# A change to a kernel

A Trainium2 kernel in raw Bass. Each change is traced through the code before it is run; then its result is given, and at the end why.

## The inputs

From the reference program:

~~~python
kernel_name = 'mk_gnn_preln_d4_gnn_r32_cd4fd2'
~~~

The reference program's inputs, by name, type and shape:

~~~text
x: float32 [3125, 64]
src: int32 [53125]
dst: int32 [53125]
edge_attr_64: float32 [53125, 64]
edge_weight: float32 [53125]
L1_gnn_W: float32 [64, 64]
L1_gnn_b: float32 [64]
L2_gnn_W_self: float32 [64, 64]
L2_gnn_W_neigh: float32 [64, 64]
L3_gnn_msg_W1: float32 [192, 128]
L3_gnn_msg_b1: float32 [128]
L3_gnn_msg_W2: float32 [128, 64]
L3_gnn_msg_b2: float32 [64]
L3_gnn_node_W1: float32 [128, 128]
L3_gnn_node_b1: float32 [128]
L3_gnn_node_W2: float32 [128, 64]
L3_gnn_node_b2: float32 [64]
L3_gnn_ln_scale: float32 [64]
L3_gnn_ln_offset: float32 [64]
~~~

## The kernel

This version passes the check below. Parts that the changes do not touch are left out, as marked.

~~~python
from contextlib import ExitStack
import concourse.bass as bass
from concourse import mybir
F32 = mybir.dt.float32
F16 = mybir.dt.float16
BF16 = mybir.dt.bfloat16
I32 = mybir.dt.int32
ALU = mybir.AluOpType
ACT = mybir.ActivationFunctionType
AX = mybir.AxisListType
N = 3125
E = 53125
D = 64
HID = 128
P = 128
NC = -(-N // P)
NPAD = NC * P
LASTN = N - (NC - 1) * P
T = -(-E // P)
FULL = E // P
TAIL = E - FULL * P
G = 4
Q = 4
IT = T // (G * Q)
ROUNDS = -(-NC // 4)
LAST_GROUP = T // G - 1
LAST_EDGES = E - LAST_GROUP * G * P
EPS = 1e-5
W = 128
assert T == G * Q * IT
B = 16
NB = -(-N // B)
WIDE = NB * B
KB = 4
BC = P // B
LASTB = NB - (NC - 1) * BC
KC, KG = 20, 5
LOW = 2048.0
THR = 208
def build(nc, x, src, dst, edge_attr, edge_weight, w1, b1, w2s, w2n, mw1, mb1, mw2, mb2,
          nw1, nb1, nw2, nb2, ln_scale, ln_offset, out):
    with ExitStack() as ctx:
        def sb(name, shape, dt=F32):
            return ctx.enter_context(nc.sbuf_tensor(name, shape, dt))
        def sem(name):
            return ctx.enter_context(nc.semaphore(name))
        table = nc.dram_tensor("table", [NPAD, D], F32, kind="Internal").ap()
        pr_table = nc.dram_tensor("pr_table", [NPAD + W, HID], F32, kind="Internal").ap()
        drel_flat = nc.dram_tensor("drel_flat", [T * P], F32, kind="Internal").ap()
        A = sb("A", [P, NC, WIDE], F16)
        a_words = A[:, :, :].rearrange("p s d -> p (s d)").bitcast(F32)
        carved = {"prep": 0, "l3": 0}
        def carve(phase, n):
            at = carved[phase]
            carved[phase] = at + n
            assert at + n <= NC * WIDE // 2
            return a_words[:, at:at + n]
        raw_dst, raw_src, raw_w = (carve("prep", 4 * P) for _ in range(3))
        raw_dst, raw_src = raw_dst.bitcast(I32), raw_src.bitcast(I32)
        src_lo, src_hi, dst_lo, dst_hi = (carve("prep", 4 * P).bitcast(I32) for _ in range(4))
        drel_t, src_t, dst_t, key_r_t, key_l_t = (carve("prep", 4 * P) for _ in range(5))
        below = carve("prep", 4 * THR)
        starts = carve("prep", THR)
        starts_i = carve("prep", THR).bitcast(I32)
        w_res = carve("prep", 4 * P)
        drel = sb("drel", [P, 4 * P])
        src_i = sb("src_i", [P, 4 * P], I32)
        wcol = sb("wcol", [P, 4 * P])
        base_row = sb("base_row", [1, T], I32)
        first_row = sb("first_row", [1, THR], I32)
        ident = sb("ident", [P, P])
        iota_row = sb("iota_row", [P, P])
        iota_p = sb("iota_p", [P, 1])
        iota_l = sb("iota_l", [P, P], F16)
        iota_r = sb("iota_r", [P, NC * B], F16)
        block_key = sb("block_key", [P, NC * BC])
        chunk_start = sb("chunk_start", [P, NC])
        ones = sb("ones", [P, 1])
        ones_row = sb("ones_row", [1, P])
        neg_half = sb("neg_half", [P, NC])
        join = sb("join", [P, D])
        w1_sb = sb("w1_sb", [D, D])
        w2_cat = sb("w2_cat", [D, 2 * D])
        w2_t = sb("w2_t", [2 * D, D])
        mw1_r = sb("mw1_r", [D, HID])
        b1_bc = sb("b1_bc", [P, D])
        xs = sb("xs", [P, NC, D])
        cur = sb("cur", [P, NC, D])
        pair = sb("pair", [P, NC * 2 * D])
        acc_mem = sb("acc_mem", [P, NPAD + W])
# ... lines 91 to 98 left out
        idx = sb("idx", [P, Q, G], I32)
        key_r, key_l, dst_c = (pair[:, k * 4 * P:(k + 1) * 4 * P] for k in range(3))
        total = pair[:, NC * D:2 * NC * D].rearrange("p (c d) -> p c d", d=D)
        hop = pair[:, 0:NC * D].rearrange("p (c d) -> p c d", d=D)
        rows1 = pair[:, 0:Q * G * D].rearrange("p (q j d) -> p q j d", q=Q, j=G)
        onehot1 = pair[:, Q * G * D:Q * G * (D + W)].rearrange("p (q j w) -> p q j w", q=Q, j=G)
        turn1 = pair[0:D, Q * G * (D + W):Q * G * (D + W) + P]
        h_nb = pair[:, :].rearrange("p (c d) -> p c d", d=2 * D)
        hs = h_nb[:, :, 0:D]
        nb = h_nb[:, :, D:2 * D]
        acc_h = acc_mem[:, :].bitcast(F16)
        hot_r = acc_h[:, 0:2 * KB * NC * B].rearrange("p (b k v) -> p b k v", b=2, k=KB)
        hot_l = acc_h[:, 2 * KB * NC * B:2 * KB * (NC * B + P)].rearrange("p (b k v) -> p b k v", b=2, k=KB)
        w_parts = acc_mem[:, :].bitcast(BF16)[:, 2 * KB * (NC * B + P):2 * KB * (NC * B + P) + 4 * P * 4].rearrange("p (t v) -> p t v", v=4)
        half = NC * 2 * D
        x_parts = [m.bitcast(F16)[:, 0:half].rearrange("p (s k d) -> p s k d", k=2, d=D)
                   for m in (acc_mem[:, 0:half // 2], pair[:, 0:half // 2])]
        sums_t = acc_mem[:, half // 2:half // 2 + 2 * 4 * P].rearrange("p (r e) -> p r e", r=2)
        ln_tmp = acc_mem[:, 0:NC * D].rearrange("p (c d) -> p c d", d=D)
        acc_t = acc_mem[0:D, :]
        hot_d = cur[:, :, :].rearrange("p c d -> p (c d)").bitcast(F16)[:, 0:KG * 4 * P].rearrange("p (g k v) -> p g k v", g=KG, k=4)
        X = carve("l3", Q * G * 2 * D).rearrange("p (q j d) -> p q j d", q=Q, j=G)
        onehot3 = carve("l3", Q * G * W).rearrange("p (q j w) -> p q j w", q=Q, j=G)
        onehot_t = carve("l3", Q * G * P).rearrange("p (q e) -> p q e", q=Q)
        drel_bc = carve("l3", Q * G * P).rearrange("p (q e) -> p q e", q=Q)
        prw = carve("l3", Q * G * HID).rearrange("p (q j h) -> p q j h", q=Q, j=G)
        x_t = carve("l3", 2 * G * P).rearrange("p (r e) -> p r e", r=2)
        hid_t = carve("l3", 2 * G * P).rearrange("p (r e) -> p r e", r=2)
        msg = carve("l3", 2 * G * D).rearrange("p (r j d) -> p r j d", r=2, j=G)
        pr_sb = carve("l3", NC * HID).rearrange("p (c h) -> p c h", h=HID)
        h_t = carve("l3", NPAD)[0:D, :]
        y1_t = carve("l3", 2 * 4 * P).rearrange("p (r e) -> p r e", r=2)
        mw1_se = carve("l3", HID)
        mb1_sb = carve("l3", 1)
        mw2_sb = carve("l3", D)
        mb2_row = carve("l3", G * D)[0:1, :]
        nw1_h = carve("l3", HID)[0:D, :]
        nw1_a = carve("l3", HID)[0:D, :]
        nb1_sb = carve("l3", 1)
        nw2_sb = carve("l3", D)
        nb2_bc = carve("l3", D)
        scale_bc = carve("l3", D)
        offset_bc = carve("l3", D)
        turn2_ring = acc_mem[:, 0:2 * 4 * P].rearrange("p (r e) -> p r e", r=2)
        scratch = a_words[:, NC * WIDE // 2 - NC * D:NC * WIDE // 2].rearrange("p (c d) -> p c d", d=D)
        big = ctx.enter_context(nc.psum_tensor("big", [P, 4, 512], F32))
        seg = ctx.enter_context(nc.psum_tensor("seg", [P, 4, 512], F32))
        big_nodes = big[:, :, :].rearrange("p a b -> p (a b)")[:, 0:NC * D].rearrange("p (c d) -> p c d", d=D)
        banks = [big[:, b, :] for b in range(4)] + [seg[:, b, :] for b in range(4)]
        ld_edges, ld_x, ld_w, ld_base, ld_l3 = sem("ld_edges"), sem("ld_x"), sem("ld_w"), sem("ld_base"), sem("ld_l3")
        fills = sem("fills")
        pads = sem("pads")
        drel_stored = sem("drel_stored")
        hots_ready = [sem(f"hots_ready{b}") for b in range(2)]
        block_built = [sem(f"block_built{b}") for b in range(2)]
        block_kept = [sem(f"block_kept{b}") for b in range(2)]
        hot_d_ready = [sem(f"hot_d_ready{g}") for g in range(KG)]
        hot_d_used = [sem(f"hot_d_used{g}") for g in range(KG)]
        gathered = [sem(f"gathered{q}") for q in range(Q)]
        idx_ready = [sem(f"idx_ready{q}") for q in range(Q)]
        onehot_ready = [sem(f"onehot_ready{q}") for q in range(Q)]
        seg_done = [sem(f"seg_done{q}") for q in range(Q)]
        edges_loaded = [sem(f"edges_loaded{q}") for q in range(Q)]
        drel_loaded = [sem(f"drel_loaded{q}") for q in range(Q)]
        prw_loaded = [sem(f"prw_loaded{q}") for q in range(Q)]
        onehot_t_ready = [sem(f"onehot_t_ready{q}") for q in range(Q)]
        transposed = [sem(f"transposed{r}") for r in range(2)]
        x_t_ready = [sem(f"x_t_ready{r}") for r in range(2)]
# ... lines 167 to 178 left out
        def ev(name):
            if name not in events:
                events[name] = sem(name)
            return events[name]
        def round_nodes(n, k):
            return big[:, (n * ROUNDS + k) % 4, 0:4 * D].rearrange("p (c d) -> p c d", d=D)
        def load_nodes(eng, row, at, n, top):
            _, v = nc.values_load_multi_w_load_instructions(
                row[0:1, bass.ds(at, n)], engines=[eng.engine], min_val=0, max_val=top,
                skip_runtime_bounds_check_because="node or tile numbers, bounded where they were made")
            return v
        block = ctx.enter_context(nc.Block())
        @block.sync
        def _(sp):
            sp.wait_ge(pads, 4)
            for raw, flat in ((raw_dst, dst), (raw_src, src), (raw_w, edge_weight)):
                raw = raw.rearrange("p (c e) -> p c e", e=P)
# ... lines 196 to 200 left out
            sp.dma_start(base_row[:, 0:FULL], dst[0:FULL * P].rearrange("(a t e) -> a t e", a=1, e=P)[:, :, 0],
                         allow_slow_non_contiguous=True).then_inc(ld_base, 16)
            sp.dma_start(base_row[:, FULL:T], dst[FULL * P:FULL * P + 1].rearrange("(a t) -> a t", a=1)).then_inc(ld_base, 16)
            for a, b in ((w1_sb[:, :], w1), (w2_cat[:, 0:D], w2s), (w2_cat[:, D:2 * D], w2n),
# ... lines 205 to 212 left out
            sp.wait_ge(table_ready, 1)
            sp.dma_start(table.rearrange("(c p) d -> p c d", p=P), cur[:, :, :]).then_inc(table_stored, 16)
            sp.wait_ge(ev("adjacency_over"), 1)
            for a, b in ((mw1_se[0:D, :], mw1[0:D, :]), (mw1_se[D:2 * D, :], mw1[2 * D:3 * D, :]),
# ... lines 217 to 222 left out
                         (mb2_row[:, 2 * D:3 * D], mb2.rearrange("(a d) -> a d", a=1)), (mb2_row[:, 3 * D:4 * D], mb2.rearrange("(a d) -> a d", a=1))):
                sp.dma_start(a, b).then_inc(ld_l3, 16)
            sp.wait_ge(table_ready, 2)
            sp.dma_start(table.rearrange("(c p) d -> p c d", p=P), hs).then_inc(table_stored, 16)
# ... lines 227 to 231 left out
            def l3_loads(it, q, base, edges):
                sp.wait_ge(seg_done[q], 1 + IT + it)
                if edges == G * P:
                    sp.dma_start(X[:, q, :, D:2 * D],
                                 edge_attr[bass.ds(base * P, G * P), :].rearrange("(j e) d -> e j d", e=P)).then_inc(edges_loaded[q], 16)
                else:
                    whole = edges // P
# ... lines 239 to 241 left out
                    sp.dma_start(X[0:edges - whole * P, q, whole, D:2 * D],
                                 edge_attr[(base + whole) * P:E, :]).then_inc(edges_loaded[q], 16)
                sp.dma_start(drel_bc[:, q, :], drel_flat[bass.ds(base * P, G * P)].partition_broadcast(P)).then_inc(drel_loaded[q], 16)
                nodes = load_nodes(sp, base_row, base, G, N - 1)
                for j in range(G):
                    sp.dma_start(prw[:, q, j, :], pr_table[bass.ds(nodes[j], W), :]).then_inc(prw_loaded[q], 16)
            with sp.Fori(0, IT - 1) as it:
                for q in range(Q):
                    l3_loads(it, q, it * (Q * G) + q * G, G * P)
            for q in range(Q):
                l3_loads(IT - 1, q, (IT - 1) * Q * G + q * G, G * P if q < Q - 1 else LAST_EDGES)
            sp.wait_ge(ev("out_ready"), 1)
            sp.dma_start(out[0:(NC - 1) * P, :].rearrange("(c p) d -> p c d", p=P), xs[:, 0:NC - 1, :]).then_inc(ev("out_stored"), 16)
            sp.dma_start(out[(NC - 1) * P:N, :], xs[0:LASTN, NC - 1, :]).then_inc(ev("out_stored"), 16)
            sp.wait_ge(ev("out_stored"), 32)
        @block.gpsimd
        def _(pool):
            pool.memset(raw_dst[:, 3 * P:4 * P], 1000000).then_inc(pads, 1)
            pool.memset(raw_src[:, 3 * P:4 * P], 0).then_inc(pads, 1)
            pool.memset(raw_w[:, 3 * P:4 * P], 0.0).then_inc(pads, 1)
            pool.memset(xs[:, NC - 1, :], 0.0).then_inc(pads, 1)
            pool.memset(ident[:, :], 0.0).then_inc(pool_chain, 1)
            pool.wait_ge(pool_chain, 1)
            pool.affine_select(out=ident[:, :], in_=ident[:, :], compare_op=ALU.not_equal, fill=1.0,
                               base=0, pattern=[[-1, P]], channel_multiplier=1).then_inc(fills, 1)
            for tile, pattern, per_partition in (
                    (iota_row[:, :], [[1, P]], 0), (iota_p[:, :], [[1, 1]], 1), (iota_l[:, :], [[1, P]], 0),
                    (iota_r[:, :], [[1, NC * B]], 0), (block_key[:, :], [[P, NC * BC]], 0), (chunk_start[:, :], [[P, NC]], 0),
                    (starts, [[B, THR]], 0)):
                pool.iota(tile, pattern, base=0, channel_multiplier=per_partition,
                          allow_small_or_imprecise_dtypes=True).then_inc(fills, 1)
            pool.memset(ones[:, :], 1.0)
            pool.memset(neg_half[:, :], -0.5)
            pool.memset(ones_row[:, :], 1.0).then_inc(fills, 1)
            def powers(k):
                pool.wait_ge(rstd_in, k)
                pool.tensor_tensor(st_b[:, :], st_a[:, :], neg_half[:, :], ALU.pow).then_inc(rstd_out, 1)
            def gathers(g, rows):
                pool.wait_ge(table_stored, 16 * (g + 1))
                with pool.Fori(0, IT) as it:
                    for q in range(Q):
                        pool.wait_ge(idx_ready[q], g * IT + it + 1)
                        pool.wait_ge(seg_done[q], 1 + g * IT + it)
                        pool.sem_inc(waits_carried, 1)
                        for j in range(G):
                            pool.indirect_dma_start(
                                out=rows[:, q, j, 0:D], out_offset=None, in_=table,
                                in_offset=bass.IndirectOffsetOnAxis(ap=idx[:, q, j:j + 1], axis=0)).then_inc(gathered[q], 16)
            pool.wait_ge(fills, 9)
            powers(1)
            powers(2)
            powers(3)
            powers(4)
            gathers(0, rows1)
            powers(5)
            powers(6)
            gathers(1, X)
            powers(7)
        def copy_idx(act, g, it, q):
            act.wait_ge(seg_done[q], 1 + g * IT + it)
            nc.scalar.copy(idx[:, q, :], src_i[:, bass.ds(it * (Q * G) + q * G, G)]).then_inc(idx_ready[q], 1)
        @block.scalar
        def _(act):
# ... lines 305 to 309 left out
            def keep_blocks(c, blocks):
                for j in range(blocks):
                    b = j % 2
                    act.wait_ge(block_built[b], c * (BC // 2) + j // 2 + 2)
                    nc.scalar.copy(A[:, :, bass.ds(c * P + j * B, B)],
                                   big[:, b, 0:NC * B].rearrange("p (s d) -> p s d", d=B)).then_inc(block_kept[b], 1)
            with act.Fori(0, NC - 1) as c:
                keep_blocks(c, BC)
            keep_blocks(NC - 1, LASTB)
            def copy_sums(n):
                for k in range(ROUNDS):
                    cols = min(4 * P, WIDE - 4 * k * P)
                    act.wait_ge(ev("sums_ps"), n * ROUNDS + k + 1)
                    if n * ROUNDS + k >= 2:
                        act.wait_ge(ev("sums_nodes"), n * ROUNDS + k - 1)
                    nc.scalar.copy(sums_t[:, k % 2, 0:cols], seg[:, 2 + k % 2, 0:cols]).then_inc(ev("sums_t"), 1)
            for n in range(3):
                copy_sums(n)
            for c in range(NC):
                act.wait_ge(ev("turn1_ps"), c + 1)
                nc.scalar.copy(turn1, seg[0:D, 0, 0:P]).then_inc(ev("turn1_ready"), 1)
            with act.Fori(0, IT) as it:
                for q in range(Q):
                    copy_idx(act, 0, it, q)
            copy_sums(3)
            for k in range(ROUNDS):
                n = min(4, NC - 4 * k) * P
                act.wait_ge(ev("turn2_ps"), k + 1)
                if k >= 2:
                    act.wait_ge(ev("turn2_used"), k - 1)
                nc.scalar.copy(turn2_ring[:, k % 2, 0:n], seg[:, k % 2, 0:n]).then_inc(ev("turn2_ready"), 1)
            for k in range(ROUNDS):
                n = min(4, NC - 4 * k) * P
                act.wait_ge(ev("h_ps"), k + 1)
                nc.scalar.copy(h_t[:, 4 * k * P:4 * k * P + n], seg[0:D, k % 4, 0:n]).then_inc(ev("h_t"), 1)
            for k in range(ROUNDS):
                chunks = min(4, NC - 4 * k)
                act.wait_ge(ev("pr_ps"), k + 1)
                nc.scalar.copy(pr_sb[:, 4 * k:4 * k + chunks, :],
                               big[:, k % 4, 0:chunks * HID].rearrange("p (c h) -> p c h", h=HID)).then_inc(ev("pr_copied"), 1)
            act.wait_ge(ev("pr_copied"), ROUNDS)
            act.sem_inc(ev("pr_ready"), 1)
            act.wait_ge(ld_l3, 15 * 16)
            with act.Fori(0, IT) as it:
                for q in range(Q):
                    copy_idx(act, 1, it, q)
                for s in range(Q + 2):
                    if s < Q:
                        r, k = s % 2, it * 2 + s // 2
                        act.wait_ge(transposed[r], k + 1)
                        act.wait_ge(hid_done[r], 1 + k)
                        nc.scalar.copy(x_t[:, r, :], big[:, r, :]).then_inc(x_t_ready[r], 1)
                    if 1 <= s <= Q:
                        r, k = (s - 1) % 2, it * 2 + (s - 1) // 2
                        act.wait_ge(hid_done[r], k + 2)
                        act.wait_ge(msg_done[r], 1 + k)
                        nc.scalar.activation(hid_t[:, r, :], big[:, 2 + r, :], ACT.Relu, bias=mb1_sb).then_inc(hid_ready[r], 1)
                    if s >= 2:
                        q = s - 2
# ... lines 369 to 376 left out
            for k in range(ROUNDS):
                n = min(4, NC - 4 * k) * P
                act.wait_ge(ev("y1_ps"), k + 1)
                if k >= 2:
                    act.wait_ge(ev("y1_used"), k - 1)
                nc.scalar.activation(y1_t[:, k % 2, 0:n], seg[:, k % 4, 0:n], ACT.Relu, bias=nb1_sb).then_inc(ev("y1_ready"), 1)
        @block.tensor
        def _(pe):
# ... lines 385 to 398 left out
            pe.wait_ge(ld_w, 16 * 5)
            nc.tensor.transpose(banks[7][:, 0:D], w2_cat[:, :], ident[0:D, 0:D]).then_inc(ev("w2_ps"), 1)
            pe.wait_ge(ev("keys_ready"), 1)
            pe.wait_ge(ev("ranges_ready"), 1)
            def blocks_and_degrees(c, blocks):
                first = load_nodes(pe, first_row, c * BC, 1, T)[0]
                degree_groups = 0
                for j in range(blocks):
                    b = j % 2
                    use = c * (BC // 2) + j // 2
                    pe.wait_ge(hots_ready[b], use + 1)
                    pe.wait_ge(block_kept[b], use + 1)
                    for k in range(KB):
                        op = nc.tensor.matmul(big[:, b, 0:NC * B], hot_l[:, b, k, :], hot_r[:, b, k, :], start=(k == 0), stop=(k == KB - 1))
                    op.then_inc(block_built[b], 1)
                    while degree_groups < (j + 1) * KG // blocks:
                        g = degree_groups
                        pe.wait_ge(hot_d_ready[g], c + 1)
                        for k in range(4):
                            t = 4 * g + k
                            op = nc.tensor.matmul(seg[:, 0, bass.ds(c * 4, 4)], hot_d[:, g, k, :], w_parts[:, bass.ds(first + t, 1), :],
                                                  start=(t == 0), stop=(t == KC - 1))
                        op.then_inc(hot_d_used[g], 1)
                        degree_groups += 1
            with pe.Fori(0, NC - 1) as c:
                blocks_and_degrees(c, BC)
            blocks_and_degrees(NC - 1, LASTB)
            for b in range(2):
                pe.wait_ge(block_kept[b], 1 + NB // 2)
            pe.sem_inc(ev("degrees_ps"), 1)
            def dense_sums(n):
                parts = x_parts[n % 2 if n < 3 else 0]
                pe.wait_ge(ev("parts_ready"), [1, 1 + ROUNDS, 1 + 2 * ROUNDS, 2 + 2 * ROUNDS][n])
                def turn_round(k):
                    pe.wait_ge(ev("sums_t"), n * ROUNDS + k + 1)
                    if n * ROUNDS + k >= 4:
                        pe.wait_ge(ev("sums_read"), n * ROUNDS + k - 3)
                    for c in range(4 * k, min(4 * k + 4, NC)):
                        wide = min(P, WIDE - c * P)
                        op = nc.tensor.matmul(round_nodes(n, k)[0:wide, c % 4, :], sums_t[:, k % 2, (c % 4) * P:(c % 4) * P + wide], join[:, :],
                                              start=True, stop=True)
                    op.then_inc(ev("sums_nodes"), 1)
# ... lines 441 to 454 left out
            for c in range(NC):
                nc.tensor.transpose(seg[0:D, 0, 0:P], cur[:, c, :], ident[:, :]).then_inc(ev("turn1_ps"), 1)
                pe.wait_ge(ev("turn1_ready"), c + 1)
                nc.tensor.matmul(big_nodes[:, c, :], turn1, w1_sb[:, :], start=(c % 8 == 0), stop=True,
                                 skip_group_check=True).then_inc(ev("turn1_used"), 1)
                pe.wait_ge(ev("turn1_used"), c + 1)
            with pe.Fori(0, IT) as it:
# ... lines 462 to 491 left out
            for k in range(ROUNDS):
                if k >= 4:
                    pe.wait_ge(ev("h_t"), k - 3)
                for c in range(4 * k, min(4 * k + 4, NC)):
                    op = nc.tensor.transpose(seg[0:D, k % 4, (c % 4) * P:(c % 4 + 1) * P], hs[:, c, :], ident[:, :])
                op.then_inc(ev("h_ps"), 1)
            for k in range(ROUNDS):
                pe.wait_ge(ev("h_t"), k + 1)
                if k >= 4:
                    pe.wait_ge(ev("pr_copied"), k - 3)
                for c in range(4 * k, min(4 * k + 4, NC)):
                    op = nc.tensor.matmul(big[:, k % 4, (c % 4) * HID:(c % 4 + 1) * HID], h_t[:, c * P:(c + 1) * P], mw1_r[:, :], start=True, stop=True)
                op.then_inc(ev("pr_ps"), 1)
            pe.wait_ge(ev("pr_copied"), ROUNDS)
            pe.wait_ge(ld_l3, 15 * 16)
            with pe.Fori(0, IT) as it:
                for s in range(Q + 3):
                    if s < Q:
                        r, k = s % 2, it * 2 + s // 2
                        pe.wait_ge(gathered[s], (it + (IT + 1)) * (16 * G))
                        pe.wait_ge(edges_loaded[s], (it + 1) * 16)
                        pe.wait_ge(x_t_ready[r], 1 + k)
                        for j in range(G):
                            op = nc.tensor.transpose(big[:, r, j * P:(j + 1) * P], X[:, s, j, :], ident[:, :])
                        op.then_inc(transposed[r], 1)
                    if 1 <= s <= Q:
# ... lines 518 to 522 left out
                        pe.wait_ge(prw_loaded[q], (it + 1) * (16 * G))
                        nc.tensor.matmul(big[:, 2 + r, :], mw1_se, x_t[:, r, :], start=True, stop=True)
                        for j in range(G):
                            op = nc.tensor.matmul(big[:, 2 + r, j * P:(j + 1) * P], prw[:, q, j, :],
                                                  onehot_t[:, q, j * P:(j + 1) * P], start=False, stop=True,
                                                  skip_group_check=True)
                        op.then_inc(hid_done[r], 1)
                    if 2 <= s <= Q + 1:
                        q = s - 2
                        r, k = q % 2, it * 2 + q // 2
                        pe.wait_ge(hid_ready[r], k + 2)
                        pe.wait_ge(msg_ready[r], 1 + k)
                        nc.tensor.matmul(seg[:, 2 + r, 0:G * D], ones_row[:, :], mb2_row, start=True, stop=True)
                        for j in range(G):
                            op = nc.tensor.matmul(seg[:, 2 + r, j * D:(j + 1) * D], hid_t[:, r, j * P:(j + 1) * P],
                                                  mw2_sb, start=False, stop=True, skip_group_check=True)
                        op.then_inc(msg_done[r], 1)
                    if s >= 3:
                        q = s - 3
                        r, k = q % 2, it * 2 + q // 2
                        pe.wait_ge(msg_ready[r], k + 2)
                        pe.wait_ge(onehot_ready[q], IT + it + 1)
                        pe.wait_ge(acc_step, Q * G - G + T + it * (Q * G) + q * G)
                        for j in range(G):
                            op = nc.tensor.matmul(seg[0:D, r, j * W:(j + 1) * W], msg[:, r, j, :], onehot3[:, q, j, :],
                                                  start=True, stop=True)
                        op.then_inc(seg_done[q], 1)
            pe.wait_ge(acc_step, Q * G + 2 * T)
            for k in range(ROUNDS + 1):
                if k < ROUNDS:
# ... lines 553 to 556 left out
                    nc.tensor.matmul(seg[:, k % 4, 0:n], nw1_h, h_t[:, cols], start=True, stop=False)
                    nc.tensor.matmul(seg[:, k % 4, 0:n], nw1_a, acc_t[:, cols], start=False, stop=True).then_inc(ev("y1_ps"), 1)
                if k >= 1:
                    pe.wait_ge(ev("y1_ready"), k)
# ... lines 561 to 565 left out
        def _(dve):
# ... lines 567 to 569 left out
            def link(op):
                links[0] += 1
                op.then_inc(dve_chain, 1)
                dve.wait_ge(dve_chain, links[0])
            def per_node(v):
                return v[:, :].rearrange("p (c a) -> p c a", a=1).broadcast_to([P, NC, D])
            def per_feature(v):
                return v.rearrange("p (a d) -> p a d", a=1).broadcast_to([P, NC, D])
            def invsqrt():
                pows[0] += 1
                dve.wait_ge(rstd_out, pows[0])
            def normalize(dst_, src_, tmp=ln_tmp):
                link(dve.tensor_reduce(st_a[:, :], src_, AX.X, ALU.add))
                link(dve.tensor_scalar(st_c[:, :], st_a[:, :], 1.0 / D, None, ALU.mult))
                link(dve.tensor_tensor(dst_, src_, per_node(st_c), ALU.subtract))
                link(dve.tensor_tensor(tmp, dst_, dst_, ALU.mult))
                link(dve.tensor_reduce(st_c[:, :], tmp, AX.X, ALU.add))
                dve.tensor_scalar(st_a[:, :], st_c[:, :], 1.0 / D, EPS, ALU.mult, ALU.add).then_inc(rstd_in, 1)
                invsqrt()
                link(dve.tensor_tensor(dst_, dst_, per_node(st_b), ALU.mult))
            def pre_ln(h):
                normalize(h, xs[:, :, :])
                link(dve.tensor_scalar(h, h, 0.0, None, ALU.max))
            def split(value, parts, rest):
                link(dve.tensor_copy(parts(0), value))
                link(dve.tensor_tensor(rest, value, parts(0), ALU.subtract))
                link(dve.tensor_copy(parts(1), rest))
                link(dve.tensor_tensor(rest, rest, parts(1), ALU.subtract))
                link(dve.tensor_copy(parts(2), rest))
            def edge_pass(n, onehot, weighted=False, l3=False):
                with dve.Fori(0, IT) as it:
                    for q in range(Q):
                        base = it * (Q * G) + q * G
                        dve.wait_ge(seg_done[q], 1 + n * IT + it)
                        for j in range(G):
                            t = base + j
                            if weighted:
                                op = dve.tensor_scalar(onehot[:, q, j, :], iota_row[:, :], drel[:, bass.ds(t, 1)], wcol[:, bass.ds(t, 1)],
                                                       ALU.is_equal, ALU.mult)
                            else:
                                op = dve.tensor_scalar(onehot[:, q, j, :], iota_row[:, :], drel[:, bass.ds(t, 1)], None, ALU.is_equal)
                        op.then_inc(onehot_ready[q], 1)
                        if l3:
                            dve.wait_ge(drel_loaded[q], (it + 1) * 16)
                            dve.tensor_scalar(onehot_t[:, q, :], drel_bc[:, q, :], iota_p[:, 0:1], None, ALU.is_equal).then_inc(onehot_t_ready[q], 1)
                    for q in range(Q):
                        base = it * (Q * G) + q * G
                        bank = q % 2 if l3 else q
                        nodes = load_nodes(dve, base_row, base, G, N - 1)
                        dve.wait_ge(seg_done[q], 2 + n * IT + it)
                        for j in range(G):
                            dve.wait_ge(acc_step, Q * G + n * T + base + j)
                            window = acc_t[:, bass.ds(nodes[j], W)]
                            dve.tensor_tensor(window, window, seg[0:D, bank, j * W:(j + 1) * W], ALU.add).then_inc(acc_step, 1)
            dve.wait_ge(ld_edges, 9 * 16)
            dve.wait_ge(fills, 9)
# ... lines 626 to 632 left out
            dve.sem_inc(ev("dst_t_ready"), 1)
            dve.tensor_tensor(key_r_t, src_hi, dst_lo, ALU.add).then_inc(ev("key_r_t_ready"), 1)
            dve.tensor_tensor(key_l_t, src_lo, dst_hi, ALU.add).then_inc(ev("key_l_t_ready"), 1)
            dve.tensor_tensor(drel_t.rearrange("p (c e) -> p c e", e=P), raw_dst.rearrange("p (c e) -> p c e", e=P),
                              raw_dst.rearrange("p (c e) -> p c e", e=P)[:, :, 0:1].broadcast_to([P, 4, P]), ALU.subtract).then_inc(ev("drel_t_ready"), 1)
            dve.tensor_copy(src_t, raw_src).then_inc(ev("src_t_ready"), 1)
            for c in range(4):
                op = dve.tensor_scalar(below[:, c * THR:(c + 1) * THR], starts, dst_t[:, c * P:c * P + 1], None, ALU.is_gt)
            op.then_inc(ev("below_ready"), 1)
            dve.wait_ge(ev("cols_ps"), 6)
            for b, t in enumerate((dst_c, key_r, key_l, drel[:, :], src_i[:, :], wcol[:, :])):
                link(dve.tensor_copy(t, banks[b]))
            link(dve.memset(w_parts, 1.0))
            split(wcol[:, :], lambda k: w_parts[:, :, 1 + k], w_res)
            dve.wait_ge(ev("w2_ps"), 1)
            link(dve.tensor_copy(w2_t[:, :], banks[7][:, 0:D]))
            dve.sem_inc(ev("keys_ready"), 1)
            dve.wait_ge(ev("counts_ps"), 1)
            link(dve.tensor_scalar(first_row[:, :], banks[6][0:1, 0:THR], 1.0, 0.0, ALU.subtract, ALU.max))
            dve.sem_inc(ev("ranges_ready"), 1)
            dve.wait_ge(ld_x, 32)
            dve.wait_ge(ld_base, 32)
            normalize(total, xs[:, :, :], tmp=scratch)
            link(dve.tensor_scalar(total, total, 0.0, None, ALU.max))
            def block_hots(c, blocks):
                firsts = load_nodes(dve, first_row, c * BC, blocks, T)
                groups = 0
                for j in range(blocks):
                    b = j % 2
                    dve.wait_ge(block_built[b], c * (BC // 2) + j // 2 + 1)
                    for k in range(KB):
                        t = firsts[j] + k
                        dve.tensor_scalar(hot_r[:, b, k, :], iota_r[:, :], key_r[:, bass.ds(t, 1)], None, ALU.is_equal)
                        op = dve.tensor_scalar(hot_l[:, b, k, :], iota_l[:, :], block_key[:, bass.ds(c * BC + j, 1)],
                                               key_l[:, bass.ds(t, 1)], ALU.add, ALU.is_equal)
                    op.then_inc(hots_ready[b], 1)
                    while groups < (j + 1) * KG // blocks:
                        dve.wait_ge(hot_d_used[groups], 1 + c)
                        for k in range(4):
                            t = firsts[0] + 4 * groups + k
                            op = dve.tensor_scalar(hot_d[:, groups, k, :], iota_l[:, :], chunk_start[:, bass.ds(c, 1)],
                                                   dst_c[:, bass.ds(t, 1)], ALU.add, ALU.is_equal)
                        op.then_inc(hot_d_ready[groups], 1)
                        groups += 1
            with dve.Fori(0, NC - 1) as c:
                block_hots(c, BC)
            block_hots(NC - 1, LASTB)
            dve.wait_ge(ev("degrees_ps"), 1)
            for g in range(KG):
                dve.wait_ge(hot_d_used[g], 1 + NC)
            link(dve.tensor_copy(deg[:, :, :], seg[:, 0, 0:4 * NC].rearrange("p (c a) -> p c a", a=4)))
            link(dve.tensor_scalar(rdeg[:, :], deg[:, :, 0], 1.0, None, ALU.max))
            dve.tensor_copy(st_a[:, :], rdeg[:, :]).then_inc(rstd_in, 1)
            link(dve.tensor_scalar(st_c[:, :], deg[:, :, 0], 0.0, None, ALU.is_gt))
            invsqrt()
            link(dve.tensor_tensor(dinv0[:, :], st_b[:, :], st_c[:, :], ALU.mult))
# ... lines 689 to 694 left out
            link(dve.tensor_tensor(st_c[:, :], st_c[:, :], dinv1[:, :], ALU.subtract))
            dve.tensor_scalar(st_a[:, :], st_c[:, :], 1.0, None, ALU.add).then_inc(rstd_in, 1)
            invsqrt()
            link(dve.tensor_tensor(dinv1[:, :], dinv1[:, :], st_b[:, :], ALU.mult))
            def split_features(buf, value, rest, cols=slice(0, NC)):
                parts = x_parts[buf]
                link(dve.tensor_copy(parts[:, cols, 0, :], value))
                link(dve.tensor_tensor(rest, value, parts[:, cols, 0, :], ALU.subtract))
                link(dve.tensor_scalar(parts[:, cols, 1, :], rest, LOW, None, ALU.mult))
# ... lines 704 to 742 left out
            for k in range(ROUNDS):
# ... lines 744 to 746 left out
                link(dve.tensor_tensor(nb[rows, cols, :], round_nodes(3, k)[rows, 0:cols.stop - cols.start, :],
                                       per_node(rdeg)[rows, cols, :], ALU.mult))
                dve.sem_inc(ev("sums_read"), 1)
            dve.sem_inc(ev("nb_ready"), 1)
            dve.wait_ge(ev("turn2_used"), ROUNDS)
            link(dve.tensor_tensor(xs[:, :, :], xs[:, :, :], big_nodes, ALU.add))
            dve.sem_inc(ev("adjacency_over"), 1)
            pre_ln(hs)
            link(dve.memset(acc_t, 0.0))
            link(dve.memset(X, 0.0))
            dve.sem_inc(table_ready, 1)
            dve.sem_inc(ev("h_L3"), 1)
            edge_pass(1, onehot3, l3=True)
            dve.wait_ge(ev("y1_used"), ROUNDS)
            dve.wait_ge(ld_l3, 15 * 16)
            link(dve.tensor_tensor(nb, big_nodes, per_feature(nb2_bc), ALU.add))
            normalize(cur[:, :, :], nb, tmp=scratch)
            link(dve.tensor_tensor(cur[:, :, :], cur[:, :, :], per_feature(scale_bc), ALU.mult))
            link(dve.tensor_tensor(cur[:, :, :], cur[:, :, :], per_feature(offset_bc), ALU.add))
            link(dve.tensor_tensor(hs, hs, cur[:, :, :], ALU.add))
            dve.tensor_tensor(xs[:, :, :], xs[:, :, :], hs, ALU.add).then_inc(ev("out_ready"), 1)
_INS = ['x', 'src', 'dst', 'edge_attr_64', 'edge_weight', 'L1_gnn_W', 'L1_gnn_b', 'L2_gnn_W_self', 'L2_gnn_W_neigh',
        'L3_gnn_msg_W1', 'L3_gnn_msg_b1', 'L3_gnn_msg_W2', 'L3_gnn_msg_b2', 'L3_gnn_node_W1', 'L3_gnn_node_b1',
        'L3_gnn_node_W2', 'L3_gnn_node_b2', 'L3_gnn_ln_scale', 'L3_gnn_ln_offset']
_OUTS = [((N, D), 'float32')]
def kernel(**inputs):
# ... lines 773 to 778 left out
    for name in _INS:
        a = _np.ascontiguousarray(inputs[name])
        arrays[f"in_{name}_dram"] = a
        args.append(nc.dram_tensor(f"in_{name}_dram", a.shape, _mybir.dt.from_np(a.dtype), kind="ExternalInput").ap())
    for i, (shape, dtype) in enumerate(_OUTS):
        dt = _mybir.dt.from_np(_np.dtype(dtype))
        args.append(nc.dram_tensor(f"out_{i}_dram", shape, dt, kind="ExternalOutput").ap())
# ... lines 786 to 790 left out
~~~

## The check

Each version is built for the chip and then run in the instruction-level simulator with its race detector on. The run must end, and the outputs must be finite and agree with the reference within bounds. A version can fail by a data race, a semaphore race, a deadlock, NaN or inf, wrong values, a read of memory that it has not written, or a refusal by the build. The simulator fills memory that was never written with NaN and refuses most reads of bytes that still belong to an earlier tile. The race detector takes semaphore waits and drains, with what follows from them, as order. Queue order serves between TensorE's matmuls and transposes, except in the row-tile case below; on another engine it does not order a compute instruction's write after an earlier compute instruction's read, whatever the distance. It also counts as data races, when nothing orders them, two engines on one PSUM bank and 32-partition quadrant, reads included; two matmuls from different row tiles of one tiling mode into one bank and quadrant; and two Pool instructions in which different Q7 cores both read or both write the same 16 partitions, the cores being counted from each operand's start partition. A wait on an engine's compute instruction covers its earlier compute instructions. Most reads of SBUF or PSUM bytes last written under another tensor's name are refused, padding included.

## Change 1, to the kernel above

~~~diff
--- before.py
+++ after.py
@@ -36,6 +36,7 @@
 LASTB = NB - (NC - 1) * BC
 KC, KG = 20, 5
 LOW = 2048.0
+NOWHERE = 4000
 THR = 208
 def build(nc, x, src, dst, edge_attr, edge_weight, w1, b1, w2s, w2n, mw1, mb1, mw2, mb2,
           nw1, nb1, nw2, nb2, ln_scale, ln_offset, out):
@@ -71,12 +72,14 @@
         ident = sb("ident", [P, P])
         iota_row = sb("iota_row", [P, P])
         iota_p = sb("iota_p", [P, 1])
-        iota_l = sb("iota_l", [P, P], F16)
+        iota_4 = sb("iota_4", [P, P, 4], F16)
+        block_rel = sb("block_rel", [P, 2, KB], F16)
+        chunk_rel = sb("chunk_rel", [P, KC], F16)
         iota_r = sb("iota_r", [P, NC * B], F16)
         block_key = sb("block_key", [P, NC * BC])
         chunk_start = sb("chunk_start", [P, NC])
         ones = sb("ones", [P, 1])
-        ones_row = sb("ones_row", [1, P])
+        ones_row = sb("ones_row", [1, P], BF16)
         neg_half = sb("neg_half", [P, NC])
         join = sb("join", [P, D])
         w1_sb = sb("w1_sb", [D, D])
@@ -108,7 +111,7 @@
         nb = h_nb[:, :, D:2 * D]
         acc_h = acc_mem[:, :].bitcast(F16)
         hot_r = acc_h[:, 0:2 * KB * NC * B].rearrange("p (b k v) -> p b k v", b=2, k=KB)
-        hot_l = acc_h[:, 2 * KB * NC * B:2 * KB * (NC * B + P)].rearrange("p (b k v) -> p b k v", b=2, k=KB)
+        hot_l = acc_h[:, 2 * KB * NC * B:2 * KB * (NC * B + P)].rearrange("p (b v k) -> p b v k", b=2, k=KB)
         w_parts = acc_mem[:, :].bitcast(BF16)[:, 2 * KB * (NC * B + P):2 * KB * (NC * B + P) + 4 * P * 4].rearrange("p (t v) -> p t v", v=4)
         half = NC * 2 * D
         x_parts = [m.bitcast(F16)[:, 0:half].rearrange("p (s k d) -> p s k d", k=2, d=D)
@@ -116,7 +119,7 @@
         sums_t = acc_mem[:, half // 2:half // 2 + 2 * 4 * P].rearrange("p (r e) -> p r e", r=2)
         ln_tmp = acc_mem[:, 0:NC * D].rearrange("p (c d) -> p c d", d=D)
         acc_t = acc_mem[0:D, :]
-        hot_d = cur[:, :, :].rearrange("p c d -> p (c d)").bitcast(F16)[:, 0:KG * 4 * P].rearrange("p (g k v) -> p g k v", g=KG, k=4)
+        hot_d = cur[:, :, :].rearrange("p c d -> p (c d)").bitcast(F16)[:, 0:KG * 4 * P].rearrange("p (g v k) -> p g v k", g=KG, k=4)
         X = carve("l3", Q * G * 2 * D).rearrange("p (q j d) -> p q j d", q=Q, j=G)
         onehot3 = carve("l3", Q * G * W).rearrange("p (q j w) -> p q j w", q=Q, j=G)
         onehot_t = carve("l3", Q * G * P).rearrange("p (q e) -> p q e", q=Q)
@@ -132,6 +135,8 @@
         mb1_sb = carve("l3", 1)
         mw2_sb = carve("l3", D)
         mb2_row = carve("l3", G * D)[0:1, :]
+        mb2_rest = carve("l3", G * D)[0:1, :]
+        mb2_parts = carve("l3", 3 * G * D // 2).bitcast(BF16)[0:1, :].rearrange("a (k d) -> a k d", k=3)
         nw1_h = carve("l3", HID)[0:D, :]
         nw1_a = carve("l3", HID)[0:D, :]
         nb1_sb = carve("l3", 1)
@@ -154,6 +159,7 @@
         block_kept = [sem(f"block_kept{b}") for b in range(2)]
         hot_d_ready = [sem(f"hot_d_ready{g}") for g in range(KG)]
         hot_d_used = [sem(f"hot_d_used{g}") for g in range(KG)]
+        block_rel_ready, chunk_rel_ready = sem("block_rel_ready"), sem("chunk_rel_ready")
         gathered = [sem(f"gathered{q}") for q in range(Q)]
         idx_ready = [sem(f"idx_ready{q}") for q in range(Q)]
         onehot_ready = [sem(f"onehot_ready{q}") for q in range(Q)]
@@ -256,7 +262,7 @@
             sp.wait_ge(ev("out_stored"), 32)
         @block.gpsimd
         def _(pool):
-            pool.memset(raw_dst[:, 3 * P:4 * P], 1000000).then_inc(pads, 1)
+            pool.memset(raw_dst[:, 3 * P:4 * P], NOWHERE).then_inc(pads, 1)
             pool.memset(raw_src[:, 3 * P:4 * P], 0).then_inc(pads, 1)
             pool.memset(raw_w[:, 3 * P:4 * P], 0.0).then_inc(pads, 1)
             pool.memset(xs[:, NC - 1, :], 0.0).then_inc(pads, 1)
@@ -265,7 +271,7 @@
             pool.affine_select(out=ident[:, :], in_=ident[:, :], compare_op=ALU.not_equal, fill=1.0,
                                base=0, pattern=[[-1, P]], channel_multiplier=1).then_inc(fills, 1)
             for tile, pattern, per_partition in (
-                    (iota_row[:, :], [[1, P]], 0), (iota_p[:, :], [[1, 1]], 1), (iota_l[:, :], [[1, P]], 0),
+                    (iota_row[:, :], [[1, P]], 0), (iota_p[:, :], [[1, 1]], 1), (iota_4[:, :, :], [[1, P], [0, 4]], 0),
                     (iota_r[:, :], [[1, NC * B]], 0), (block_key[:, :], [[P, NC * BC]], 0), (chunk_start[:, :], [[P, NC]], 0),
                     (starts, [[B, THR]], 0)):
                 pool.iota(tile, pattern, base=0, channel_multiplier=per_partition,
@@ -409,14 +415,14 @@
                     pe.wait_ge(hots_ready[b], use + 1)
                     pe.wait_ge(block_kept[b], use + 1)
                     for k in range(KB):
-                        op = nc.tensor.matmul(big[:, b, 0:NC * B], hot_l[:, b, k, :], hot_r[:, b, k, :], start=(k == 0), stop=(k == KB - 1))
+                        op = nc.tensor.matmul(big[:, b, 0:NC * B], hot_l[:, b, :, k], hot_r[:, b, k, :], start=(k == 0), stop=(k == KB - 1))
                     op.then_inc(block_built[b], 1)
                     while degree_groups < (j + 1) * KG // blocks:
                         g = degree_groups
                         pe.wait_ge(hot_d_ready[g], c + 1)
                         for k in range(4):
                             t = 4 * g + k
-                            op = nc.tensor.matmul(seg[:, 0, bass.ds(c * 4, 4)], hot_d[:, g, k, :], w_parts[:, bass.ds(first + t, 1), :],
+                            op = nc.tensor.matmul(seg[:, 0, bass.ds(c * 4, 4)], hot_d[:, g, :, k], w_parts[:, bass.ds(first + t, 1), :],
                                                   start=(t == 0), stop=(t == KC - 1))
                         op.then_inc(hot_d_used[g], 1)
                         degree_groups += 1
@@ -504,6 +510,7 @@
                 op.then_inc(ev("pr_ps"), 1)
             pe.wait_ge(ev("pr_copied"), ROUNDS)
             pe.wait_ge(ld_l3, 15 * 16)
+            pe.wait_ge(ev("mb2_ready"), 1)
             with pe.Fori(0, IT) as it:
                 for s in range(Q + 3):
                     if s < Q:
@@ -532,7 +539,8 @@
                         r, k = q % 2, it * 2 + q // 2
                         pe.wait_ge(hid_ready[r], k + 2)
                         pe.wait_ge(msg_ready[r], 1 + k)
-                        nc.tensor.matmul(seg[:, 2 + r, 0:G * D], ones_row[:, :], mb2_row, start=True, stop=True)
+                        for part in range(3):
+                            nc.tensor.matmul(seg[:, 2 + r, 0:G * D], ones_row[:, :], mb2_parts[:, part, :], start=(part == 0), stop=(part == 2))
                         for j in range(G):
                             op = nc.tensor.matmul(seg[:, 2 + r, j * D:(j + 1) * D], hid_t[:, r, j * P:(j + 1) * P],
                                                   mw2_sb, start=False, stop=True, skip_group_check=True)
@@ -590,7 +598,7 @@
             def pre_ln(h):
                 normalize(h, xs[:, :, :])
                 link(dve.tensor_scalar(h, h, 0.0, None, ALU.max))
-            def split(value, parts, rest):
+            def split3(value, parts, rest):
                 link(dve.tensor_copy(parts(0), value))
                 link(dve.tensor_tensor(rest, value, parts(0), ALU.subtract))
                 link(dve.tensor_copy(parts(1), rest))
@@ -643,7 +651,7 @@
             for b, t in enumerate((dst_c, key_r, key_l, drel[:, :], src_i[:, :], wcol[:, :])):
                 link(dve.tensor_copy(t, banks[b]))
             link(dve.memset(w_parts, 1.0))
-            split(wcol[:, :], lambda k: w_parts[:, :, 1 + k], w_res)
+            split3(wcol[:, :], lambda k: w_parts[:, :, 1 + k], w_res)
             dve.wait_ge(ev("w2_ps"), 1)
             link(dve.tensor_copy(w2_t[:, :], banks[7][:, 0:D]))
             dve.sem_inc(ev("keys_ready"), 1)
@@ -656,23 +664,25 @@
             link(dve.tensor_scalar(total, total, 0.0, None, ALU.max))
             def block_hots(c, blocks):
                 firsts = load_nodes(dve, first_row, c * BC, blocks, T)
+                def equal_four(out_, four):
+                    return dve.tensor_tensor(out_, four.rearrange("p (a k) -> p a k", a=1).broadcast_to([P, P, 4]), iota_4[:, :, :], ALU.is_equal)
+                dve.wait_ge(hot_d_used[KG - 1], 1 + c)
+                dve.tensor_scalar(chunk_rel[:, :], dst_c[:, bass.ds(firsts[0], KC)], chunk_start[:, bass.ds(c, 1)], None,
+                                  ALU.subtract).then_inc(chunk_rel_ready, 1)
                 groups = 0
                 for j in range(blocks):
                     b = j % 2
                     dve.wait_ge(block_built[b], c * (BC // 2) + j // 2 + 1)
+                    dve.tensor_scalar(block_rel[:, b, :], key_l[:, bass.ds(firsts[j], KB)], block_key[:, bass.ds(c * BC + j, 1)], None,
+                                      ALU.subtract).then_inc(block_rel_ready, 1)
                     for k in range(KB):
-                        t = firsts[j] + k
-                        dve.tensor_scalar(hot_r[:, b, k, :], iota_r[:, :], key_r[:, bass.ds(t, 1)], None, ALU.is_equal)
-                        op = dve.tensor_scalar(hot_l[:, b, k, :], iota_l[:, :], block_key[:, bass.ds(c * BC + j, 1)],
-                                               key_l[:, bass.ds(t, 1)], ALU.add, ALU.is_equal)
-                    op.then_inc(hots_ready[b], 1)
+                        dve.tensor_scalar(hot_r[:, b, k, :], iota_r[:, :], key_r[:, bass.ds(firsts[j] + k, 1)], None, ALU.is_equal)
+                    dve.wait_ge(block_rel_ready, c * BC + j + 1)
+                    equal_four(hot_l[:, b, :, :], block_rel[:, b, :]).then_inc(hots_ready[b], 1)
                     while groups < (j + 1) * KG // blocks:
+                        dve.wait_ge(chunk_rel_ready, c + 1)
                         dve.wait_ge(hot_d_used[groups], 1 + c)
-                        for k in range(4):
-                            t = firsts[0] + 4 * groups + k
-                            op = dve.tensor_scalar(hot_d[:, groups, k, :], iota_l[:, :], chunk_start[:, bass.ds(c, 1)],
-                                                   dst_c[:, bass.ds(t, 1)], ALU.add, ALU.is_equal)
-                        op.then_inc(hot_d_ready[groups], 1)
+                        equal_four(hot_d[:, groups, :, :], chunk_rel[:, 4 * groups:4 * groups + 4]).then_inc(hot_d_ready[groups], 1)
                         groups += 1
             with dve.Fori(0, NC - 1) as c:
                 block_hots(c, BC)
@@ -756,6 +766,9 @@
             link(dve.memset(X, 0.0))
             dve.sem_inc(table_ready, 1)
             dve.sem_inc(ev("h_L3"), 1)
+            dve.wait_ge(ld_l3, 15 * 16)
+            split3(mb2_row, lambda k: mb2_parts[:, k, :], mb2_rest)
+            dve.sem_inc(ev("mb2_ready"), 1)
             edge_pass(1, onehot3, l3=True)
             dve.wait_ge(ev("y1_used"), ROUNDS)
             dve.wait_ge(ld_l3, 15 * 16)
~~~

### Trace

1. Hunks in order.
 - `NOWHERE = 4000` is a new constant.
 - `iota_l` becomes `iota_4` [P, 128, 4] F16; `block_rel` [P, 2, 4] and `chunk_rel` [P, 20], both F16, are new; `ones_row` becomes BF16.
 - `hot_l` (in `acc_mem`) and `hot_d` (in `cur`) have k innermost.
 - `mb2_rest` and `mb2_parts` are carved from A in phase l3.
 - Semaphores `block_rel_ready`, `chunk_rel_ready` and the event `mb2_ready` are added.
 - The pool memset pads `raw_dst` with 4000, and one iota fills `iota_4`.
 - Matmul operands become `hot_l[:, b, :, k]` and `hot_d[:, g, :, k]`.
 - PE waits for `mb2_ready`; the mb2 matmul into `seg[:, 2 + r, 0:256]` becomes three.
 - `split` is renamed `split3`.
 - `block_hots` is rewritten around `equal_four`.
 - DVE splits `mb2_row` before the last edge pass.

2. Sizes: N=3125, NC=25, T=416, NB=196, BC=8, LASTB=196-192=4. The l3 carve sums to 5*2048 + 2*1024 + 512 + 2*3200 + 1024 = 20224 words. The small weights, with the new 256 + 384, add about 1600, giving roughly 21.8k. `scratch` starts at 39200-1600=37600, so there is no overlap. `mb2_parts` has 384 words = 768 BF16 = 3*256, which fits its rearrange.

3. SBUF space, in bytes per partition. A is 156800; `drel`, `src_i`, `wcol` 6144; `base_row` and `first_row` 2496; constants up to `neg_half`, old sizes, 3600; `join` to `b1_bc` 2048; `xs`, `cur`, `pair`, `acc_mem` 6400+6400+12800+13312=38912. The printed sum is 210000, plus `idx` 64. Lines 91 to 98 are left out; seven names used later (`deg`, `rdeg`, `dinv0`, `dinv1`, `st_a`, `st_b`, `st_c`) suggest about 1000. The change adds 768+16+40-256=568, giving about 211.6k. The Trainium skill's SBUF page gives about 208 KiB usable, 212992. About 1.3 KB remains; the exact total cannot be formed. Rounding each small tensor to 32 bytes would cost about 300 more, which still fits. A small risk stays.

4. Does 4000 still match nothing? `starts` reaches 207*16=3312, below 4000, so `below` is 0 for padding-only tiles as with 1000000. In tile 415, `drel_t` at padding is at least 4000-3124=876, outside `iota_row` 0..127. `chunk_start` is at most 3072, so `chunk_rel` for padding is at least 928. The lines computing `dst_hi` are left out; `block_key` in steps of 128 per 16 nodes implies 4000//16*128=32000. The last key is 195*128=24960, leaving 7040. No match arises.

5. Is F16 safe for differences? Wanted values 0..127 are exact. The largest magnitude is about 32000, below the F16 maximum of 65504; rounding above 2048 moves a value by at most 8, never into 0..127. The old 1000000 would have overflowed; 4000 does not. `iota_4` holds v at (v, k) for all four k. The result equals the old test `iota + key == key_l`.

6. Shapes: `block_rel[:, b, :]` is [P, 4], viewed [P, 1, 4] and broadcast to [P, 128, 4]; `iota_4` and `hot_l[:, b, :, :]` are [P, 128, 4]. Both SBUF inputs start at partition 0, so the two-quadrant hazard is absent. `hot_l` still occupies elements 3200..4223 of `acc_h`, and `w_parts` starts at 4224. `hot_d` uses 2560 of 6400 F16 elements. `hot_l[:, b, :, k]` is 128 columns of step 4 within the partition, a legal stationary operand. Reads `bass.ds(firsts[j], 4)` and `bass.ds(firsts[0], 20)` end at most at 420 and 436, below 512.

7. `block_rel` read after write: the write increments `block_rel_ready`; the wait is `c * BC + j + 1`. At c=0, j=0 that is 1; c=10, j=3 gives 84; c=24, j=3 gives 196. One increment per block matches exactly, with no later increment issued before the wait. The VectorE page says the drain does not protect a same-engine read after write, but the semaphore wait does.

8. Can block j overwrite `block_rel[b]` while block j-2 still reads? The write follows `dve.wait_ge(block_built[b], c * 4 + j // 2 + 1)`. For c=0, j=2 that is 2: the initial one plus PE use 0, which waited on `hots_ready[0]` >= 1, attached to the `equal_four` of j=0. The read is finished. At c=1, j=0 the wait is 5, covering use 3 (j=6). `hots_ready` is now on `equal_four` alone, which covers the earlier `hot_r` writes too.

9. `chunk_rel` reuse: the write follows `dve.wait_ge(hot_d_used[KG - 1], 1 + c)`. At c=1 this needs 2: PE finished group 4 of chunk 0 after `hot_d_ready[4]` >= 1, attached to the last `equal_four` of that chunk, covering groups 0..3. The read side waits `chunk_rel_ready` >= c+1, again exact. Could the earlier wait close a cycle? PE reaches group 4 at j=7 in a full chunk ((8*5)//8=5), using only blocks and groups DVE issued in that same chunk, plus ACT's `block_kept`. In the last chunk j=3 gives 5. No cycle forms.

10. First-read check: DVE passes `fills` >= 9 beforehand. The count is 1 affine_select + 7 iotas + 1 for `ones_row` = 9, unchanged. `chunk_rel` is written in all 20 columns and read as five fours. `block_rel[b]` is written in all four.

11. mb2: DVE waits `ld_l3` >= 240 after incrementing `table_ready` and `h_L3`. The printed ld_l3 loads are issued after `adjacency_over`, already signalled, before SP waits for `table_ready` 2. Lines 227 to 231 are left out; anything there waiting on `pr_ready` depends on ACT and PE work that precedes PE's `mb2_ready` wait. Thus the new waits form no visible cycle. Each `split3` step is linked, so `sem_inc(mb2_ready)` follows completed writes of all three parts.

12. The three matmuls are BF16 by BF16, K=1, 256 columns in one bank. Flags: part 0 start; parts 1 and 2 add, as the PSUM page states for set bits; the fp32 `hid_t` matmuls then add as before. All three use the same row tile, and the `hid_ready` and `msg_ready` waits still stand before the first. Three BF16 parts carry about 24 bits, so the bias is kept. No printed line reads `ones_row` elsewhere; the left-out PE lines cannot be seen.

13. Leftovers of the rename: `split` has one printed call, now `split3`; `split_features` is separate. Three added semaphores, against roughly 120 in use, stay under the 256 on the core, of which some are reserved.

14. Weighing: no certain fault was found. The residual risks are the space total and an unseen reader of `ones_row`. The riskiest new access is the rewrite of `chunk_rel` across chunks, closed by `dve.wait_ge(hot_d_used[KG - 1], 1 + c)`; `block_rel` is closed by the `block_built[b]` wait. The forecast is that the version passes.

Verdict before the run: it passes the check (chance of passing: 86 in 100).

### Result

The version passed the check.

## Why change 1 passed

A near version produced NaN or inf:

~~~text
NonfiniteError: chunk_rel has 15744 nonfinite elements, 24.0234375%
~~~

From that version to this one:

~~~diff
--- before.py
+++ after.py
@@ -37,4 +37,5 @@
 KC, KG = 20, 5
 LOW = 2048.0
+NOWHERE = 4000
 THR = 208
 def build(nc, x, src, dst, edge_attr, edge_weight, w1, b1, w2s, w2n, mw1, mb1, mw2, mb2,
@@ -262,5 +263,5 @@
         @block.gpsimd
         def _(pool):
-            pool.memset(raw_dst[:, 3 * P:4 * P], 1000000).then_inc(pads, 1)
+            pool.memset(raw_dst[:, 3 * P:4 * P], NOWHERE).then_inc(pads, 1)
             pool.memset(raw_src[:, 3 * P:4 * P], 0).then_inc(pads, 1)
             pool.memset(raw_w[:, 3 * P:4 * P], 0.0).then_inc(pads, 1)
~~~

The easiest break was the new F16 store of a difference. `chunk_rel` is F16 and holds `dst_c` minus `chunk_start`; `chunk_start` is at most 3072. In its printed lines the kernel before the change put 1000000 only in 32-bit data and built `hot_d` by comparing it with `ALU.is_equal`, so no printed F16 tensor held it.

In the near version the padding gives at least 1000000-3072 = 996928, far above the F16 maximum of 65504, so the store becomes inf. With `NOWHERE = 4000` the difference lies between 928 and 4000: finite and outside 0..127.

The message fits exactly. `equal_four` reads four columns broadcast to [P, P, 4], which is 128*128*4 = 65536 elements, and 15744/65536 = 24.0234375%. Edge tile 415 holds 53125-415*128 = 5 real edges, so 123 partitions are padding, and 123*128 = 15744. Likely the group read was tiles 412 to 415.

The deciding rule is the F16 range, which is arithmetic, together with the simulator's refusal of nonfinite values, which comes from the message. An inf would match no iota value, so the chip's output might still be right (not run).

The trace in hindsight. Step 5 decided it: "The old 1000000 would have overflowed; 4000 does not", with step 4's 928 and 7040, which recount correctly. One false number, step 6: "`hot_d` uses 2560 of 6400 F16 elements". `cur` has 25*64 = 1600 words, so 3200 F16 elements (6400 bytes); 2560 still fits. Step 14 named the `chunk_rel` rewrite as the riskiest access, while the near version broke on its range.

Step 3's "about 1000", step 4's `dst_hi`, step 8's initial `block_built` count and step 13's "roughly 120" rested on left-out lines or a guess. The pass settles the space doubt and the unseen-reader doubt about `ones_row` for this check.

To carry over. When a comparison against padding is rewritten as a subtraction stored in F16, check that the padding constant minus the smallest offset stays below 65504, and that the padding constant minus the largest offset still falls outside the range of values to be matched.
